# A change to a kernel

A Trainium2 kernel in raw Bass. Each change is traced through the code before it is run; then its result is given, and at the end why.

## The inputs

From the reference program:

~~~python
kernel_name = 'mk_conv_seq_d1_conv_nchw256_8cfa4f'
~~~

The reference program's inputs, by name, type and shape:

~~~text
x: float32 [8, 256, 64, 64]
L0_conv_ln_w: float32 [256]
L0_conv_ln_b: float32 [256]
L0_conv_in_proj_w: float32 [1160, 256]
L0_conv_conv_w: float32 [640, 1, 3, 3]
L0_conv_conv_b: float32 [640]
L0_conv_A_log: float32 [8]
L0_conv_D: float32 [8]
L0_conv_dt_bias: float32 [8]
L0_conv_rms_w: float32 [512]
L0_conv_out_proj_w: float32 [256, 512]
~~~

## The kernel

This version passes the check below. Parts that the changes do not touch are left out, as marked.

~~~python
import numpy as np
from concourse import mybir
from concourse.alu_op_type import AluOpType as ALU
F32 = mybir.dt.float32
BF16 = mybir.dt.bfloat16
F16 = mybir.dt.float16
ACT = mybir.ActivationFunctionType
P = 128
B, DIM, IMG = 8, 256, 64
DINNER, DSTATE, HEADS = 512, 64, 8
HD = DINNER // HEADS
KT = DIM // P
UT = (DINNER + 2 * DSTATE) // P
XT = DINNER // P
DPROJ = 2 * DINNER + 2 * DSTATE + HEADS
ROWS = 8
TOK = ROWS * IMG
CH = TOK // P
GPB = IMG // ROWS
GROUPS = B * GPB
PAD = IMG + 2
EPS = 1e-5
CONSTS = 25
TAPS = 9
VT = (0, 1, 2)
AT = (3, 4)
PIECES = 3
XSCALE, YSCALE = 64.0, 32.0
WMAX = 1024.0
TINY = 1e-30
SPLIT = ((0, 0), (0, 1), (1, 0))
NEVER = -2.0 ** 100
PER = dict(
    mean_done=1, var_done=1, u_done=UT, z_done=CH, dt_done=1, decay_done=1, xt_done=CH, gb_done=CH, d_done=CH,
    ydiag_done=CH, yoff_done=CH, state_done=CH, yt_done=CH, o_done=2,
    centered=1, xc_scaled=1, xn_hi=1, z_biased=CH, dt_biased=1, dt_ready=1, da_ready=1, xdt_ready=CH, dx_ready=CH,
    gb_ready=CH, yoff_scaled=CH, m_ready=CH, y_summed=CH, yn_ready=CH, s_ready=CH, out_ready=2,
    conv_step=TAPS * len(VT), tap_made=TAPS * len(AT), tap_added=(TAPS - 1) * len(AT),
    xn_ready=1, acs_done=1, acs_hi=1, acs_rest=1, acs_mid=1, acs_lo=1, yd_added=CH, xd_ready=CH, s_decayed=CH, y_gated=CH,
    squared=1, lnvar=1, rstd_ready=1, u_ready=UT, top_halo=1, bottom_halo=UT, dt_abs=1, dt_exp=1, dt_log=1,
    dec_ready=1, e_ready=CH, ss_ready=CH, rms_log=CH, rms_ready=CH, yt_hi=CH, ynt_ready=CH, z_ready=CH, conv_ready=UT + 1,
)
class At:
    def __init__(self, j, i):
        self.j, self.i = j, i
    def __add__(self, k):
        return At(self.j + k, self.i)
    def __sub__(self, k):
        return At(self.j - k, self.i)
    @property
    def known(self):
        return self.j + GPB * self.i if isinstance(self.i, int) else None
    @property
    def exists(self):
        return self.known is None or 0 <= self.known < GROUPS
J0 = 5
LOOPS = (GROUPS - GPB) // GPB
LAST = GROUPS + 2
def steps(eng, body):
    for j in range(-1, J0):
        body(At(j, 0))
    with eng.Fori(0, LOOPS) as i:
        for j in range(J0, J0 + GPB):
            body(At(j, i))
    for j in range(J0, J0 + LAST - (J0 + GPB * LOOPS) + 1):
        body(At(j, LOOPS))
def build(nc, x, w_in, ln_w, ln_b, conv_w, conv_b, conv_bc, a_log, d_skip, dt_bias, rms_w, w_out, out):
    from contextlib import ExitStack
    with ExitStack() as ctx:
        def sb(name, shape, dt=F32):
            return ctx.enter_context(nc.sbuf_tensor(name, [P, *shape], dt))
        sem = {k: ctx.enter_context(nc.semaphore(k)) for k in PER}
        dma = {k: [ctx.enter_context(nc.semaphore(f"{k}{r}")) for r in range(2)]
               for k in ("x_loaded", "xr_loaded", "out_stored", "hi_placed", "mid_placed", "lo_placed")}
        w_loaded = ctx.enter_context(nc.semaphore("w_loaded"))
        const_ready = ctx.enter_context(nc.semaphore("const_ready"))
        w_scaled = ctx.enter_context(nc.semaphore("w_scaled"))
        bias_done = ctx.enter_context(nc.semaphore("bias_done"))
        w_peak = ctx.enter_context(nc.semaphore("w_peak"))
        w_peak_moved = ctx.enter_context(nc.semaphore("w_peak_moved"))
        w_step = ctx.enter_context(nc.semaphore("w_step"))
        bias_ready = ctx.enter_context(nc.semaphore("bias_ready"))
        a_exp = ctx.enter_context(nc.semaphore("a_exp"))
        def bank(name, n=1):
            return ctx.enter_context(nc.psum_tensor(name, [P, n, 512], F32))
# ... lines 86 to 99 left out
        mean_w, ones, ident, tri, after = (sb(n, [P]) for n in ("mean_w", "ones", "ident", "tri", "after"))
# ... lines 101 to 106 left out
        pr = sb("pr", [2, len(AT), ROWS, IMG])
# ... lines 108 to 133 left out
        def count(name, n, k=None):
            per = PER[name]
            k = per - 1 if k is None else k
            if n.known is not None:
                return n.known * per + k + 1 if n.known >= 0 else 0
            assert n.j >= 0, (name, n.j)
            return n.i * (GPB * per) + (n.j * per + k + 1)
        def chunk(n, c):
            return (n + c // CH, c % CH)
        def landed(n):
            if n.known is not None and n.known < 0:
                return 0
            return n.i * (GPB // 2 * 16) + 16 * (n.j // 2 + 1)
        def transferred(n):
            if n.known is not None:
                return max(n.known + 1, 0) * 16
            return n.i * (GPB * 16) + (n.j + 1) * 16
        def heads(ap, w=HD):
            return ap.rearrange("p (h d) -> p h d", h=HEADS)
        def per_head(ap, w=HD, rows=P):
            return ap.unsqueeze(2).to_broadcast([rows, HEADS, w])
        U, O, Z = (lambda m: ("u", 0, m, "u_ready")), (lambda m: ("o", -3, m, "out_ready")), (
            lambda c: ("z", -1, c, "z_biased"))
        ACS = ("acs", -1, 0, "acs_rest")
        MEAN, VAR = ("mean", 1, 0, "centered"), ("var", 1, 0, "lnvar")
        FILL = [([Z(0)], [MEAN, Z(1)]), ([U(0), U(1)], [U(2), VAR]), ([U(3), Z(2)], [U(4), ACS]),
                ([Z(3)], [O(0), O(1)])]
        BIG = [use for pair in FILL for half in pair for use in half]
        NBIG = len(BIG)
        where = {(b[0], b[2]): q for q, b in enumerate(BIG)}
        def big_bank(t, what, part=0):
            return (t.j * NBIG + where[what, part]) % 2
# ... lines 166 to 180 left out
        def _(sp):
            for dst, src in ((w_raw, w_in), (wo_raw, w_out), (lnw_sb, ln_w), (lnb_sb, ln_b), (cw_sb, conv_w),
                             (cb_sb, conv_b), (rms_sb, rms_w), (alog_sb, a_log), (dsk_sb, d_skip),
                             (dtb_sb, dt_bias)):
                sp.dma_start(dst if dst in (w_raw, wo_raw) else dst[:], src).then_inc(w_loaded, 16)
            sp.dma_start(cbc_sb[0:DSTATE, :], conv_bc).then_inc(w_loaded, 16)
            def image(dram, n):
                g = n.j % GPB
                return dram[n.i + n.j // GPB, :, :, g * TOK:(g + 1) * TOK]
            def load(n):
                if n.exists:
                    sp.wait_ge(sem["centered"], count("centered", n - 2))
                    sp.dma_start(xb[:, n.j % 2], image(x, n)).then_inc(dma["x_loaded"][n.j % 2], 16)
            def step(t):
                if t.known == -1:
                    load(t + 1)
                load(t + 2)
                n = t - 2
                if n.exists:
                    sp.wait_ge(dma["out_stored"][(n - 2).j % 2], landed(n - 2))
                    sp.dma_start(xr[:, n.j % 2], image(x, n)).then_inc(dma["xr_loaded"][n.j % 2], 16)
                n = t - 1
                if n.exists:
                    for name, ready, a in (("hi_placed", "acs_hi", 0), ("mid_placed", "acs_mid", 1),
                                           ("lo_placed", "acs_lo", 2)):
                        sp.wait_ge(sem[ready], count(ready, n))
                        for side in range(2):
                            sp.dma_start(sums[a * HEADS:(a + 1) * HEADS, side, n.j % 2, :],
                                         pieces[0:HEADS, a, :]).then_inc(dma[name][side], 16)
                n = t - 3
                if n.exists:
                    sp.wait_ge(sem["out_ready"], count("out_ready", n))
                    sp.dma_start(image(out, n), xr[:, n.j % 2]).then_inc(dma["out_stored"][n.j % 2], 16)
            steps(sp, step)
            for stored in dma["out_stored"]:
                sp.wait_ge(stored, GROUPS // 2 * 16)
        @block.tensor
        def _(pe):
# ... lines 219 to 236 left out
            def mean(t):
                n = t + 1
                if n.exists:
                    pe.wait_ge(dma["x_loaded"][n.j % 2], landed(n))
                    big_free(pe, t, "mean")
                    for k in range(KT):
                        last = pe.matmul(big[:, big_bank(t, "mean"), :], mean_w[:], xb[:, n.j % 2, k, :],
                                         start=k == 0, stop=k == KT - 1)
                    last.then_inc(sem["mean_done"], 1)
            def var(t):
                n = t + 1
                if n.exists:
                    pe.wait_ge(sem["squared"], count("squared", n))
                    big_free(pe, t, "var")
                    for k in range(KT):
                        last = pe.matmul(big[:, big_bank(t, "var"), :], mean_w[:], sq[:, k, :],
                                         start=k == 0, stop=k == KT - 1)
                    last.then_inc(sem["var_done"], 1)
            def project_u(t, m):
                if t.exists:
                    if m == 0:
                        pe.wait_ge(sem["xn_ready"], count("xn_ready", t))
                    big_free(pe, t, "u", m)
                    for i, (a, b) in enumerate(SPLIT):
                        for k in range(KT):
                            last = pe.matmul(big[:, big_bank(t, "u", m), :],
                                             w_sb[:, a, k, DINNER + m * P:DINNER + (m + 1) * P],
                                             xn[:, t.j % 4, b, k, :],
                                             start=i + k == 0, stop=i == len(SPLIT) - 1 and k == KT - 1)
                    last.then_inc(sem["u_done"], 1)
            def project_z(t, c):
                n = t - 1
                if n.exists:
                    big_free(pe, t, "z", c)
                    for i, (a, b) in enumerate(SPLIT):
                        for k in range(KT):
                            last = pe.matmul(big[:, big_bank(t, "z", c), :],
                                             xn[:, n.j % 4, b, k, c * P:(c + 1) * P], w_sb[:, a, k, 0:DINNER],
                                             start=i + k == 0, stop=i == len(SPLIT) - 1 and k == KT - 1)
                    last.then_inc(sem["z_done"], 1)
# ... lines 277 to 289 left out
            def decays(t):
                n = t - 1
                if n.exists:
                    pe.wait_ge(sem["da_ready"], count("da_ready", n))
                    pe.wait_ge(sem["dt_biased"], count("dt_biased", n))
                    pe.wait_ge(sem["gb_ready"], count("gb_ready", *chunk(t - 2, -1)))
                    for k, w in enumerate((tri, after, ones)):
                        last = pe.matmul(sm[:, 0, 32 * k:32 * k + 32], w[:],
                                         da[:, n.j % 2], start=True, stop=True)
                    last.then_inc(sem["decay_done"], 1)
            def running_sum(t):
                n = t - 1
                if n.exists:
                    big_free(pe, t, "acs")
                    for c in range(CH):
                        last = pe.matmul(big[0:HEADS, big_bank(t, "acs"), c * P:(c + 1) * P],
                                         da[:, n.j % 2, c, :], tri[:], start=True, stop=True)
                    last.then_inc(sem["acs_done"], 1)
            def project_out(t, m):
                n = t - 3
                if n.exists:
                    if m == 0:
                        pe.wait_ge(sem["ynt_ready"], count("ynt_ready", n))
                    big_free(pe, t, "o", m)
                    for i, (a, b) in enumerate(SPLIT):
                        for k in range(XT):
                            last = pe.matmul(big[:, big_bank(t, "o", m), :], wo_sb[:, a, k, m * P:(m + 1) * P],
                                             ynt[:, b, k, :],
                                             start=i + k == 0, stop=i == len(SPLIT) - 1 and k == XT - 1)
                    last.then_inc(sem["o_done"], 1)
# ... lines 320 to 352 left out
            def off(t, c):
                n, k = chunk(t - 2, c - 1)
                if not n.exists:
                    return
                start = n.j % GPB == 0 and k == 0
                pe.wait_ge(sem["s_ready"], count("s_ready", *chunk(n, k - 1)))
                s = zeros if start else st[:, (k - 1) % 2]
                pe.matmul(yops[:, 0, :], ct[0:DSTATE, n.j % 2, k * P:(k + 1) * P], s[0:DSTATE, :],
                          start=True, stop=True).then_inc(sem["yoff_done"], 1)
            def diag(t, c):
                n, k = chunk(t - 2, c - 1)
                if not n.exists:
                    return
                pe.wait_ge(sem["m_ready"], count("m_ready", n, k))
                pe.wait_ge(sem["y_summed"], count("y_summed", *chunk(n, k - 1)))
                for h in range(HEADS):
                    last = pe.matmul(ydps[:, 0, h * HD:(h + 1) * HD], em[:, k % 2, h, :],
                                     xdt[:, k % 2, h * HD:(h + 1) * HD], start=True, stop=True)
                last.then_inc(sem["ydiag_done"], 1)
            def state(t, c):
                n, k = chunk(t - 2, c - 1)
                if not n.exists:
                    return
                pe.wait_ge(sem["xd_ready"], count("xd_ready", n, k))
                pe.wait_ge(sem["yoff_scaled"], count("yoff_scaled", n, k))
                pe.matmul(yops[0:DSTATE, 0, :], btok[:, k % 2, :], xd[:, k % 2, :],
                          start=True, stop=True).then_inc(sem["state_done"], 1)
# ... lines 380 to 392 left out
            def fill(t, uses):
                for what, _, part, _ in uses:
                    if what in ("mean", "var", "acs"):
                        {"mean": mean, "var": var, "acs": running_sum}[what](t)
                    else:
                        {"u": project_u, "o": project_out, "z": project_z}[what](t, part)
            def step(t):
                for c in range(CH):
                    off(t, c - 1)
                    fill(t, FILL[c][0])
                    if c == 1:
                        decays(t)
                    diag(t, c - 1)
                    first(t, c - 1)
                    state(t, c - 1)
                    fill(t, FILL[c][1])
                    if c == CH - 1:
                        project_dt(t)
                    turn(t, c - 1)
            steps(pe, step)
        @block.scalar
        def _(act):
# ... lines 415 to 418 left out
            def square(t):
                n = t + 1
                if n.exists:
                    act.wait_ge(sem["centered"], count("centered", n))
                    act.wait_ge(sem["var_done"], count("var_done", n - 1))
                    act.activation(sq[:], xc[:], ACT.Square).then_inc(sem["squared"], 1)
            def rstd_of(t):
                n = t + 1
                if n.exists:
                    act.wait_ge(sem["var_done"], count("var_done", n))
                    act.wait_ge(sem["xc_scaled"], count("xc_scaled", n - 1))
                    act.activation(rstd[:], big[:, big_bank(t, "var"), :], ACT.Ln,
                                   bias=EPS / XSCALE ** 2, scale=1.0 / XSCALE ** 2).then_inc(sem["lnvar"], 1)
                    act.wait_ge(sem["lnvar"], count("lnvar", n))
                    act.activation(rstd[:], rstd[:], ACT.Exp, scale=-0.5).then_inc(sem["rstd_ready"], 1)
            def xn_upper(t):
                n = t + 1
                if n.exists:
                    act.wait_ge(sem["xc_scaled"], count("xc_scaled", n))
                    act.wait_ge(sem["z_done"], count("z_done", n - 4))
                    act.activation(xn[:, n.j % 4, 0], xc[:], ACT.Copy).then_inc(sem["xn_hi"], 1)
            def top(t):
                n = t
                if n.exists:
                    act.wait_ge(sem["conv_step"], count("conv_step", n - 2))
                    act.wait_ge(sem["u_ready"], count("u_ready", n - 1))
                    dst = u[:, n.j % 2, :, 0, 1:IMG + 1]
                    if n.j % GPB == 0:
                        src = zeros[:, 0:UT * IMG].rearrange("p (m w) -> p m w", m=UT)
                    else:
                        src = u[:, (n.j - 1) % 2, :, ROWS, 1:IMG + 1]
                    act.activation(dst, src, ACT.Copy).then_inc(sem["top_halo"], 1)
            def u_rows(t, m):
                n = t
                if n.exists:
                    act.wait_ge(sem["u_done"], count("u_done", n, m))
                if (n - 1).exists:
                    dst = u[:, (n.j - 1) % 2, m, ROWS + 1, 1:IMG + 1]
                    if n.j % GPB == 0:
                        i = act.activation(dst, zeros[:, 0:IMG], ACT.Copy)
                    else:
                        i = act.activation(dst, big[:, big_bank(t, "u", m), 0:IMG], ACT.Identity,
                                           bias=ubias[:, m:m + 1])
                    i.then_inc(sem["bottom_halo"], 1)
                elif n.known == 0:
                    act.activation(junk[:, 0:IMG], zeros[:, 0:IMG], ACT.Copy).then_inc(sem["bottom_halo"], 1)
                    if m < UT - 1:
                        act.wait_ge(sem["bottom_halo"], count("bottom_halo", n, m))
                if n.exists:
                    act.activation(u[:, n.j % 2, m, 1:ROWS + 1, 1:IMG + 1],
                                   big[:, big_bank(t, "u", m), :].rearrange("p (r w) -> p r w", r=ROWS),
                                   ACT.Identity, bias=ubias[:, m:m + 1]).then_inc(sem["u_ready"], 1)
            def softplus(t):
                n = t
                if n.exists:
                    act.wait_ge(sem["dt_biased"], count("dt_biased", n))
                    v, a = dtv[:, n.j % 4], dta[:, n.j % 4]
                    act.activation(a, v, ACT.Abs).then_inc(sem["dt_abs"], 1)
                    act.wait_ge(sem["dt_abs"], count("dt_abs", n))
                    act.activation(a, a, ACT.Exp, scale=-1.0).then_inc(sem["dt_exp"], 1)
                    act.wait_ge(sem["dt_exp"], count("dt_exp", n))
                    act.activation(a, a, ACT.Ln, bias=1.0).then_inc(sem["dt_log"], 1)
            def decays(t):
                n = t - 1
                if n.exists:
                    act.wait_ge(sem["decay_done"], count("decay_done", n))
                    act.activation(dec[:, n.j % 4].rearrange("p k c h -> p (k c h)"), sm[:, 0, 0:96],
                                   ACT.Exp).then_inc(sem["dec_ready"], 1)
            def split_hi(t):
                n = t - 1
                if n.exists:
                    act.wait_ge(sem["acs_done"], count("acs_done", n))
                    for placed in dma["hi_placed"]:
                        act.wait_ge(placed, transferred(n - 1))
                    act.wait_ge(sem["d_done"], count("d_done", n - 2))
                    act.activation(pieces[0:HEADS, 0, :], big[0:HEADS, big_bank(t, "acs"), :], ACT.Copy).then_inc(
                        sem["acs_hi"], 1)
            def split_mid(t):
                n = t - 1
                if n.exists:
                    act.wait_ge(sem["acs_rest"], count("acs_rest", n))
                    for placed in dma["mid_placed"]:
                        act.wait_ge(placed, transferred(n - 1))
                    act.activation(pieces[0:HEADS, 1, :], rest[0:HEADS, :], ACT.Copy).then_inc(sem["acs_mid"], 1)
            def small(t, c):
                n, k = chunk(t - 2, c)
                if n.exists:
                    act.wait_ge(sem["gb_done"], count("gb_done", n, k))
                    act.wait_ge(sem["m_ready"], count("m_ready", *chunk(n, k - 2)))
                    act.wait_ge(sem["state_done"], count("state_done", *chunk(n, k - 2)))
                    act.activation(gm_btok[:, k % 2, :], sm[:, 0, 0:P + DSTATE], ACT.Copy).then_inc(
                        sem["gb_ready"], 1)
            def exps(t, c):
                n, k = chunk(t - 2, c)
                if n.exists:
                    act.wait_ge(sem["d_done"], count("d_done", n, k))
                    act.wait_ge(sem["ydiag_done"], count("ydiag_done", *chunk(n, k - 2)))
                    act.activation(em[:, k % 2].rearrange("p h q -> p (h q)"),
                                   dps[:].rearrange("p k q -> p (k q)"), ACT.Exp).then_inc(sem["e_ready"], 1)
            def rms_of(t, c):
                n, k = chunk(t - 2, c - 2)
                if n.exists:
                    act.wait_ge(sem["y_gated"], count("y_gated", n, k))
                    act.wait_ge(sem["yn_ready"], count("yn_ready", *chunk(n, k - 2)))
                    act.wait_ge(sem["ss_ready"], count("ss_ready", *chunk(n, k - 1)))
                    act.activation(junk[:], yb[:, k, :], ACT.Square,
                                   accum_out=rms[:, k % 2, 0:1]).then_inc(sem["ss_ready"], 1)
                    act.wait_ge(sem["ss_ready"], count("ss_ready", n, k))
                    act.activation(rms[:, k % 2, 1:2], rms[:, k % 2, 0:1], ACT.Ln,
                                   bias=EPS / YSCALE ** 2, scale=1.0 / (DINNER * YSCALE ** 2)).then_inc(sem["rms_log"], 1)
                    act.wait_ge(sem["rms_log"], count("rms_log", n, k))
                    act.activation(rms[:, k % 2, 2:3], rms[:, k % 2, 1:2], ACT.Exp, scale=-0.5).then_inc(
                        sem["rms_ready"], 1)
            def normalise(t, c):
                n, k = chunk(t - 2, c - 2)
                if n.exists:
                    act.wait_ge(sem["rms_ready"], count("rms_ready", n, k))
                    act.activation(yb[:, k, :], yb[:, k, :], ACT.Copy, scale=rms[:, k % 2, 2:3]).then_inc(
                        sem["yn_ready"], 1)
            def turned(t, c):
                n, k = chunk(t - 2, c - 3)
                if n.exists:
                    act.wait_ge(sem["yt_done"], count("yt_done", n, k))
                    if k == 0:
                        act.wait_ge(sem["o_done"], count("o_done", n - 1))
                    act.activation(ynt[:, 0, :, k * P:(k + 1) * P],
                                   tps[:, 0, :].rearrange("p (j q) -> p j q", j=XT),
                                   ACT.Copy).then_inc(sem["yt_hi"], 1)
            def silu_x(t, tiles):
                n = t - 2
                if not n.exists:
                    return
                act.wait_ge(sem["yoff_done"], count("yoff_done", n - 2))
                for m in tiles:
                    if m in VT:
                        act.wait_ge(sem["conv_step"], count("conv_step", n, (TAPS - 1) * len(VT) + m))
                    else:
                        act.wait_ge(sem["tap_added"], count("tap_added", n))
                    act.activation(xs[:, n.j % 2, m, :], acc[:, m].rearrange("p r w -> p (r w)"), ACT.Silu,
                                   bias=cb_sb[:, m:m + 1]).then_inc(sem["conv_ready"], 1)
            def silu_bc(t):
                n = t - 2
                if not n.exists:
                    return
                act.wait_ge(sem["tap_added"], count("tap_added", n))
                for dst, rows, bias in ((bt, slice(0, DSTATE), cb_sb[0:DSTATE, XT:UT]),
                                        (ct, slice(DSTATE, P), cb_sb[DSTATE:P, XT:UT])):
                    act.activation(dst[0:DSTATE, n.j % 2, :], acc[rows, XT].rearrange("p r w -> p (r w)"),
                                   ACT.Silu, bias=cbc_sb[0:DSTATE, :] if dst is ct else bias).then_inc(
                                       sem["conv_ready"], 1)
            def silu_z(t, c):
                n = t - 2
                if n.exists:
                    act.wait_ge(sem["z_biased"], count("z_biased", n, c))
                    act.activation(z[:, n.j % 2, c, :], z[:, n.j % 2, c, :], ACT.Silu,
                                   scale=unscale[:, 0:1]).then_inc(sem["z_ready"], 1)
            def taps(t, lo, hi):
                n = t - 1
                if not n.exists:
                    return
                for q in range(lo, hi):
                    tap, a = divmod(q, len(AT))
                    m = AT[a]
                    dy, dx_ = divmod(tap, 3)
                    if q == 0:
                        act.wait_ge(sem["top_halo"], count("top_halo", n))
                        act.wait_ge(sem["u_ready"], count("u_ready", n))
                        act.wait_ge(sem["conv_ready"], count("conv_ready", n - 1))
                    if dy == 2 and dx_ == 0:
                        act.wait_ge(sem["bottom_halo"], count("bottom_halo", n + 1, m))
                    if tap > 2:
                        act.wait_ge(sem["tap_added"], count("tap_added", n, q - 3 * len(AT)))
                    elif tap:
                        act.wait_ge(sem["tap_added"], count("tap_added", n - 1))
                    dst = pr[:, tap % 2, a] if tap else acc[:, m]
                    act.activation(dst, u[:, n.j % 2, m, dy:dy + ROWS, dx_:dx_ + IMG], ACT.Copy,
                                   scale=cw_sb[:, m, tap:tap + 1]).then_inc(sem["tap_made"], 1)
            def step(t):
                for c in range(CH):
                    if c:
                        turned(t, c - 1)
                    rms_of(t, c - 1)
                    normalise(t, c - 1)
                    if c == 3:
                        xn_upper(t)
                    if c == 0:
                        softplus(t - 1)
                        turned(t, c - 1)
                        for k in range(CH):
                            silu_z(t, k)
                        silu_x(t, range(XT))
                        silu_bc(t)
                        act.preload_act_table_set("natural_log_exp_and_others")
                    if c == 1:
                        decays(t)
                    for what, _, part, _ in FILL[c][0]:
                        if what == "u":
                            if part == 0:
                                top(t)
                            u_rows(t, part)
                    exps(t, c - 1)
                    small(t, c - 1)
                    if c == 3:
                        split_mid(t)
                    taps(t, *((0, 0), (3, 5), (7, 11), (13, 15))[c])
                    for what, _, part, _ in FILL[c][1]:
                        if what == "u":
                            u_rows(t, part)
                        if what == "var":
                            rstd_of(t)
                        if what == "acs":
                            split_hi(t)
                    taps(t, *((0, 3), (5, 7), (11, 13), (15, 18))[c])
                    if c == 0:
                        square(t)
            steps(act, step)
        @block.vector
        def _(dve):
            dve.wait_ge(w_loaded, 16 * 11)
            for k in range(KT):
                i = dve.tensor_copy(lnb_bc[:, k, :], lnb_sb[:, k:k + 1].to_broadcast([P, P]))
            i.then_inc(w_scaled, 1)
            dve.wait_ge(bias_done, 2)
            for k in range(KT):
                i = dve.tensor_scalar(w_raw[:, k, :], w_raw[:, k, :], lnw_sb[:, k:k + 1], None, ALU.mult)
            i.then_inc(w_scaled, 1)
            for k in range(XT):
                i = dve.tensor_scalar(wo_raw[:, k, :], wo_raw[:, k, :], rms_sb[:, k:k + 1], None, ALU.mult)
            i.then_inc(w_scaled, 1)
            dve.tensor_copy(ubias[:], sm[:, 0, 0:UT]).then_inc(bias_ready, 1)
            dve.tensor_copy(zbias[:], ydps[:, 0, :]).then_inc(bias_ready, 1)
            dve.tensor_tensor(dtbias[:], dtb_sb[:], yops[:, 0, 0:HEADS], ALU.add).then_inc(bias_ready, 1)
            dve.wait_ge(w_scaled, 3)
            for p, (lo, hi) in enumerate(((0, after_w), (after_w, after_wo))):
                for a, op in enumerate((ALU.max, ALU.min)):
                    dve.tensor_reduce(peak[:, a, p:p + 1], room[:, lo:hi], mybir.AxisListType.X, op).then_inc(
                        w_peak, 1)
            dve.wait_ge(w_peak, 4)
            dve.scalar_tensor_tensor(peak[:, 2, :], peak[:, 1, :], -1.0, peak[:, 0, :], ALU.mult, ALU.max).then_inc(
                w_peak, 1)
            dve.wait_ge(w_peak_moved, 1)
            dve.tensor_reduce(peaks[0:2, 0:1], sm[0:2, 0, 0:P], mybir.AxisListType.X, ALU.max).then_inc(w_peak, 1)
            dve.wait_ge(w_peak, 6)
            dve.tensor_scalar(peaks[0:2, 1:3], ident[0:2, 0:2], peaks[0:2, 0:1], None, ALU.mult).then_inc(w_peak, 1)
            dve.wait_ge(w_peak_moved, 2)
            dve.tensor_scalar(wscale[:, 0], sm[:, 0, 0:2], 1.0 / WMAX, TINY, ALU.mult, ALU.max).then_inc(w_step, 1)
            dve.wait_ge(w_step, 1)
            dve.reciprocal(wscale[:, 1], wscale[:, 0]).then_inc(w_step, 1)
            dve.wait_ge(w_step, 2)
            for p, by in enumerate((XSCALE, YSCALE)):
                i = dve.tensor_scalar(scale[:, p:p + 1], wscale[:, 1, p:p + 1], by, None, ALU.mult)
            i.then_inc(w_step, 1)
            dve.wait_ge(w_step, 3)
            dve.reciprocal(unscale[:], scale[:]).then_inc(w_step, 1)
            dve.wait_ge(w_step, 4)
            for p, (raw, dst) in enumerate(((w_raw, w_sb), (wo_raw, wo_sb))):
                dve.tensor_scalar(raw, raw, wscale[:, 1, p:p + 1], None, ALU.mult).then_inc(w_step, 1)
                dve.wait_ge(w_step, 5 + 3 * p)
                dve.tensor_copy(dst[:, 0], raw).then_inc(w_step, 1)
                dve.wait_ge(w_step, 6 + 3 * p)
                dve.tensor_tensor(dst[:, 1], raw, dst[:, 0], ALU.subtract).then_inc(w_step, 1)
            dve.tensor_scalar(ubias[:], ubias[:], scale[:, 0:1], None, ALU.mult).then_inc(w_step, 1)
            dve.tensor_scalar(zbias[:], zbias[:], scale[:, 0:1], None, ALU.mult).then_inc(w_step, 1)
            dve.tensor_scalar(cw_sb[:].rearrange("p m a -> p (m a)"), cw_sb[:].rearrange("p m a -> p (m a)"),
                              unscale[:, 0:1], None, ALU.mult).then_inc(w_step, 1)
            dve.wait_ge(w_step, 13)
            dve.wait_ge(a_exp, 1)
            dve.tensor_scalar(a_sb[:], a_sb[:], -1.0, None, ALU.mult).then_inc(bias_ready, 1)
            dve.wait_ge(bias_ready, 4)
            dve.nop().then_inc(w_scaled, 1)
            dve.wait_ge(const_ready, CONSTS)
            def center(t):
                n = t + 1
                if n.exists:
                    dve.wait_ge(sem["mean_done"], count("mean_done", n))
                    dve.wait_ge(sem["xn_ready"], count("xn_ready", n - 1))
                    dve.tensor_tensor(xc[:], xb[:, n.j % 2],
                                      big[:, big_bank(t, "mean"), :].unsqueeze(1).to_broadcast([P, KT, TOK]),
                                      ALU.subtract).then_inc(sem["centered"], 1)
            def z_bias(t, c):
                n = t - 1
                if n.exists:
                    dve.wait_ge(sem["z_done"], count("z_done", n, c))
                    dve.wait_ge(sem["y_gated"], count("y_gated", n - 2, c))
                    dve.tensor_tensor(z[:, n.j % 2, c, :], big[:, big_bank(t, "z", c), :], zbias[:],
                                      ALU.add).then_inc(sem["z_biased"], 1)
            def dt_bias_add(t):
                n = t
                if n.exists:
                    dve.wait_ge(sem["dt_done"], count("dt_done", n))
                    dve.scalar_tensor_tensor(dtv[:, n.j % 4], sm[:, 0, 0:32].rearrange("p (c h) -> p c h", c=CH),
                                             unscale[:, 0:1],
                                             dtbias[:].unsqueeze(1).to_broadcast([P, CH, HEADS]),
                                             ALU.mult, ALU.add).then_inc(sem["dt_biased"], 1)
            def dt_end(t):
                n = t
                if n.exists:
                    dve.wait_ge(sem["dt_log"], count("dt_log", n))
                    dve.scalar_tensor_tensor(dt[:, n.j % 4], dtv[:, n.j % 4], 0.0, dta[:, n.j % 4],
                                             ALU.max, ALU.add).then_inc(sem["dt_ready"], 1)
                    dve.wait_ge(sem["dt_ready"], count("dt_ready", n))
                    dve.tensor_tensor(da[:, n.j % 2], dt[:, n.j % 4],
                                      a_sb[:].unsqueeze(1).to_broadcast([P, CH, HEADS]),
                                      ALU.mult).then_inc(sem["da_ready"], 1)
            def x_tokens(t, c):
                n, k = chunk(t - 2, c)
                if n.exists:
                    dve.wait_ge(sem["xt_done"], count("xt_done", n, k))
                    dve.wait_ge(sem["xd_ready"], count("xd_ready", *chunk(n, k - 2)))
                    dve.wait_ge(sem["ydiag_done"], count("ydiag_done", *chunk(n, k - 2)))
                    dve.tensor_tensor(heads(xdt[:, k % 2, :]), heads(tps[:, 0, :]),
                                      per_head(dt[:, n.j % 4, k, :]), ALU.mult).then_inc(sem["xdt_ready"], 1)
                    dve.wait_ge(sem["yd_added"], count("yd_added", *chunk(n, k - 2)))
                    dve.tensor_tensor(heads(dx[:, k % 2, :]), heads(tps[:, 0, :]), per_head(dsk_sb[:]),
                                      ALU.mult).then_inc(sem["dx_ready"], 1)
            def masked(t, c):
                n, k = chunk(t - 2, c)
                if n.exists:
                    dve.wait_ge(sem["e_ready"], count("e_ready", n, k))
                    dve.wait_ge(sem["gb_ready"], count("gb_ready", n, k))
                    dve.tensor_tensor(em[:, k % 2], em[:, k % 2],
                                      gm[:, k % 2, :].unsqueeze(1).to_broadcast([P, HEADS, P]),
                                      ALU.mult).then_inc(sem["m_ready"], 1)
            def off_scale(t, c):
                n, k = chunk(t - 2, c - 1)
                if n.exists:
                    dve.wait_ge(sem["yoff_done"], count("yoff_done", n, k))
                    dve.wait_ge(sem["yt_done"], count("yt_done", *chunk(n, k - 4)))
                    dve.tensor_tensor(heads(yb[:, k, :]), heads(yops[:, 0, :]),
                                      per_head(dec[:, n.j % 4, 0, k, :]), ALU.mult).then_inc(sem["yoff_scaled"], 1)
            def sum_y(t, c):
                n, k = chunk(t - 2, c - 1)
                if n.exists:
                    dve.wait_ge(sem["ydiag_done"], count("ydiag_done", n, k))
                    dve.wait_ge(sem["yoff_scaled"], count("yoff_scaled", n, k))
                    dve.tensor_tensor(yb[:, k, :], yb[:, k, :], ydps[:, 0, :],
                                      ALU.add).then_inc(sem["y_summed"], 1)
            def split_rest(t):
                n = t - 1
                if n.exists:
                    dve.wait_ge(sem["acs_hi"], count("acs_hi", n))
                    dve.tensor_tensor(rest[0:HEADS, :], big[0:HEADS, big_bank(t, "acs"), :],
                                      pieces[0:HEADS, 0, :], ALU.subtract).then_inc(sem["acs_rest"], 1)
            def split_lo(t):
                n = t - 1
                if n.exists:
                    dve.wait_ge(sem["acs_mid"], count("acs_mid", n))
                    for placed in dma["lo_placed"]:
                        dve.wait_ge(placed, transferred(n - 1))
                    dve.tensor_tensor(pieces[0:HEADS, 2, :], rest[0:HEADS, :], pieces[0:HEADS, 1, :],
                                      ALU.subtract).then_inc(sem["acs_lo"], 1)
            def new_state(t, c):
                n, k = chunk(t - 2, c - 1)
                if n.exists:
                    dve.wait_ge(sem["state_done"], count("state_done", n, k))
                    dve.wait_ge(sem["s_decayed"], count("s_decayed", n, k))
                    dve.tensor_tensor(st[0:DSTATE, k % 2, :], sd[0:DSTATE, :], yops[0:DSTATE, 0, :],
                                      ALU.add).then_inc(sem["s_ready"], 1)
            def turned_rest(t, c):
                n, k = chunk(t - 2, c - 3)
                if n.exists:
                    dve.wait_ge(sem["yt_hi"], count("yt_hi", n, k))
                    tok = slice(k * P, (k + 1) * P)
                    dve.tensor_tensor(ynt[:, 1, :, tok], tps[:, 0, :].rearrange("p (j q) -> p j q", j=XT),
                                      ynt[:, 0, :, tok], ALU.subtract).then_inc(sem["ynt_ready"], 1)
            def finish(t, m):
                n = t - 3
                if n.exists:
                    dve.wait_ge(sem["o_done"], count("o_done", n, m))
                    if m == 0:
                        dve.wait_ge(dma["xr_loaded"][n.j % 2], landed(n))
                    dve.scalar_tensor_tensor(xr[:, n.j % 2, m, :], big[:, big_bank(t, "o", m), :],
                                             unscale[:, 1:2], xr[:, n.j % 2, m, :],
                                             ALU.mult, ALU.add).then_inc(sem["out_ready"], 1)
            def convolve(t, lo, hi):
                n = t - 1
                if not n.exists:
                    return
                for q in range(lo, hi):
                    tap, m = divmod(q, len(VT))
                    m = VT[m]
                    dy, dx_ = divmod(tap, 3)
                    if q == 0:
                        dve.wait_ge(sem["top_halo"], count("top_halo", n))
                        dve.wait_ge(sem["u_ready"], count("u_ready", n))
                    if dy == 2 and dx_ == 0:
                        dve.wait_ge(sem["bottom_halo"], count("bottom_halo", n + 1, m))
                    src = u[:, n.j % 2, m, dy:dy + ROWS, dx_:dx_ + IMG]
                    w = cw_sb[:, m, tap:tap + 1]
                    if tap:
                        dve.wait_ge(sem["conv_step"], count("conv_step", n, q - len(VT)))
                    else:
                        dve.wait_ge(sem["conv_ready"], count("conv_ready", n - 1, m))
                    if tap:
                        i = dve.scalar_tensor_tensor(acc[:, m], src, w, acc[:, m], ALU.mult, ALU.add)
                    else:
                        i = dve.tensor_scalar(acc[:, m], src, w, None, ALU.mult)
                    i.then_inc(sem["conv_step"], 1)
            def step(t):
                for c in range(CH):
                    off_scale(t, c - 1)
                    turned_rest(t, c - 1)
                    if c != 1:
                        z_bias(t, c)
                    convolve(t, *((0, 0), (3, 7), (11, 13), (18, 21))[c])
                    sum_y(t, c - 1)
                    x_tokens(t, c - 1)
                    new_state(t, c - 1)
                    if c == 0:
                        dt_end(t - 1)
                        center(t)
                        z_bias(t, 1)
                    convolve(t, *((0, 2), (7, 9), (13, 16), (21, 23))[c])
                    if c == 2:
                        split_rest(t)
                    if c == 3:
                        split_lo(t)
                        finish(t, 0)
                        convolve(t, 23, 25)
                        finish(t, 1)
                        dt_bias_add(t)
                    masked(t, c - 1)
                    convolve(t, *((2, 3), (9, 11), (16, 18), (25, 27))[c])
            steps(dve, step)
        @block.gpsimd
        def _(pool):
            pool.memset(mean_w[:], 1.0 / DIM).then_inc(const_ready, 1)
            pool.memset(ones[:], 1.0).then_inc(const_ready, 1)
            pool.memset(zeros[:], 0.0).then_inc(const_ready, 1)
            pool.memset(u[:], 0.0).then_inc(const_ready, 1)
            for c in (ident, tri, after):
                last = pool.memset(c[:], 1.0)
            last.then_inc(const_ready, 1)
            pool.wait_ge(const_ready, 5)
            pool.affine_select(out=ident[:], in_=ident[:], compare_op=ALU.is_equal, fill=0.0, base=0,
                               pattern=[[-1, P]], channel_multiplier=1).then_inc(const_ready, 1)
            pool.affine_select(out=tri[:], in_=tri[:], compare_op=ALU.is_ge, fill=0.0, base=0,
                               pattern=[[1, P]], channel_multiplier=-1).then_inc(const_ready, 1)
            pool.affine_select(out=after[:], in_=after[:], compare_op=ALU.is_gt, fill=0.0, base=0,
                               pattern=[[-1, P]], channel_multiplier=1).then_inc(const_ready, 1)
            pool.memset(yb[:], 0.0).then_inc(const_ready, 1)
            pool.wait_ge(const_ready, 9)
            pool.memset(junk[:], 0.0).then_inc(const_ready, 1)
            pool.memset(sums[:, 0], 1.0).then_inc(const_ready, 1)
            pool.memset(sums[:, 1], NEVER).then_inc(const_ready, 1)
            pool.memset(of_head_s[:], NEVER).then_inc(const_ready, 1)
            pool.memset(of_head_q[:], 0.0).then_inc(const_ready, 1)
            pool.wait_ge(const_ready, 14)
            def select(tile, compare_op, fill, base, pattern):
                pool.affine_select(out=tile, in_=tile, compare_op=compare_op, fill=fill, base=base,
                                   pattern=pattern, channel_multiplier=1).then_inc(const_ready, 1)
            taken = PIECES * HEADS
            by_token, by_head = [[0, 2 * CH], [-1, P]], [[0, HEADS], [-1, P]]
            select(sums[:, 0].rearrange("p k (c q) -> p (k c) q", q=P), ALU.is_equal, 0.0, 0, by_token)
            select(sums[:, 1].rearrange("p k (c q) -> p (k c) q", q=P), ALU.is_gt, 0.0, -taken, by_token)
            select(of_head_s[:], ALU.is_gt, 0.0, 0, by_head)
            select(of_head_q[:], ALU.not_equal, 1.0, -taken, by_head)
            pool.wait_ge(const_ready, 18)
            select(of_head_s[:], ALU.is_ge, 0.0, -taken, [[0, HEADS], [0, P]])
            for a in range(PIECES):
                pool.wait_ge(const_ready, 19 + 2 * a)
                select(of_head_s[:], ALU.not_equal, -1.0, -HEADS * a, [[-1, HEADS], [0, P]])
                select(of_head_q[:], ALU.not_equal, 1.0, -HEADS * a, [[-1, HEADS], [0, P]])
            pool.wait_ge(const_ready, CONSTS)
            pool.wait_ge(w_loaded, 16 * 11)
            def product(out_, a, b, name, op=ALU.mult):
                pool.tensor_tensor(out_, a, b, op).then_inc(sem[name], 1)
            def norm(t):
                n = t + 1
                if n.exists:
                    pool.wait_ge(sem["rstd_ready"], count("rstd_ready", n))
                    product(xc[:], xc[:], rstd[:].unsqueeze(1).to_broadcast([P, KT, TOK]), "xc_scaled")
            def xn_lower(t):
                n = t + 1
                if n.exists:
                    pool.wait_ge(sem["xn_hi"], count("xn_hi", n))
                    product(xn[:, n.j % 4, 1], xc[:], xn[:, n.j % 4, 0], "xn_ready", ALU.subtract)
            def skip(t, c):
                n, k = chunk(t - 2, c - 1)
                if n.exists:
                    pool.wait_ge(sem["y_summed"], count("y_summed", n, k))
                    product(yb[:, k, :], yb[:, k, :], dx[:, k % 2, :], "yd_added", ALU.add)
            def decayed_x(t, c):
                n, k = chunk(t - 2, c)
                if n.exists:
                    pool.wait_ge(sem["xdt_ready"], count("xdt_ready", n, k))
                    pool.wait_ge(sem["state_done"], count("state_done", *chunk(n, k - 2)))
                    product(heads(xd[:, k % 2, :]), heads(xdt[:, k % 2, :]), per_head(dec[:, n.j % 4, 1, k, :]),
                            "xd_ready")
            def decayed_state(t, c):
                n, k = chunk(t - 2, c - 1)
                if n.exists:
                    pool.wait_ge(sem["s_ready"], count("s_ready", *chunk(n, k - 1)))
                    start = n.j % GPB == 0 and k == 0
                    s = zeros[0:DSTATE, :] if start else st[0:DSTATE, (k - 1) % 2, :]
                    product(heads(sd[0:DSTATE, :]), heads(s), per_head(dec[0:DSTATE, n.j % 4, 2, k, :], rows=DSTATE),
                            "s_decayed")
            def gate(t, c):
                n, k = chunk(t - 2, c - 1)
                if n.exists:
                    pool.wait_ge(sem["yd_added"], count("yd_added", n, k))
                    pool.wait_ge(sem["z_ready"], count("z_ready", n, k))
                    product(yb[:, k, :], yb[:, k, :], z[:, n.j % 2, k, :], "y_gated")
            def add_taps(t, lo, hi):
                n = t - 1
                if n.exists:
                    for q in range(lo, hi):
                        tap, a = divmod(q, len(AT))
                        pool.wait_ge(sem["tap_made"], count("tap_made", n, q + len(AT)))
                        if tap:
                            pool.wait_ge(sem["tap_added"], count("tap_added", n, q - len(AT)))
                        product(acc[:, AT[a]], acc[:, AT[a]], pr[:, (tap + 1) % 2, a], "tap_added", ALU.add)
            def step(t):
                for c in range(CH):
                    decayed_state(t, c - 1)
                    if c == 0:
                        xn_lower(t - 1)
                    add_taps(t, *((0, 0), (0, 2), (5, 7), (9, 12))[c])
                    skip(t, c - 1)
                    if c == 2:
                        norm(t)
                    decayed_x(t, c - 1)
                    gate(t, c - 1)
                    add_taps(t, *((0, 0), (2, 5), (7, 9), (12, 16))[c])
            steps(pool, step)
def kernel(x, L0_conv_ln_w, L0_conv_ln_b, L0_conv_in_proj_w, L0_conv_conv_w, L0_conv_conv_b, L0_conv_A_log,
           L0_conv_D, L0_conv_dt_bias, L0_conv_rms_w, L0_conv_out_proj_w):
    import concourse.bacc as bacc
    from concourse.bass_utils import run_bass_kernel_spmd
    def rows(a, n):
        a = np.asarray(a)
        return np.ascontiguousarray(np.moveaxis(a.reshape(n, P, *a.shape[1:]), 0, 1))
    def everywhere(a):
        return np.ascontiguousarray(np.broadcast_to(np.asarray(a), (P, a.shape[0])))
    xv = np.ascontiguousarray(np.asarray(x).reshape(B, KT, P, IMG * IMG).transpose(0, 2, 1, 3))
    arrays = {
        "x": xv,
        "w_in": rows(np.asarray(L0_conv_in_proj_w).T, KT),
        "ln_w": rows(L0_conv_ln_w, KT), "ln_b": rows(L0_conv_ln_b, KT),
        "conv_w": rows(np.asarray(L0_conv_conv_w).reshape(UT * P, TAPS), UT), "conv_b": rows(L0_conv_conv_b, UT),
        "conv_bc": np.ascontiguousarray(np.asarray(L0_conv_conv_b)[-DSTATE:, None]),
        "a_log": everywhere(L0_conv_A_log), "d_skip": everywhere(L0_conv_D),
        "dt_bias": everywhere(L0_conv_dt_bias),
        "rms_w": rows(L0_conv_rms_w, XT), "w_out": rows(np.asarray(L0_conv_out_proj_w).T, XT),
    }
    nc = bacc.Bacc("TRN2", target_bir_lowering=False, num_devices=1)
    args = [nc.dram_tensor(f"in_{k}", a.shape, mybir.dt.from_np(a.dtype), kind="ExternalInput").ap()
            for k, a in arrays.items()]
    out = nc.dram_tensor("out", xv.shape, F32, kind="ExternalOutput").ap()
    build(nc, *args, out)
    r = run_bass_kernel_spmd(nc, [{f"in_{k}": a for k, a in arrays.items()}], core_ids=[0])
    got = r.results[0]["out"]
    return np.ascontiguousarray(got.transpose(0, 2, 1, 3)).reshape(B, DIM, IMG, IMG)
~~~

## The check

Each version is built for the chip and then run in the instruction-level simulator with its race detector on. The run must end, and the outputs must be finite and agree with the reference within bounds. A version can fail by a data race, a semaphore race, a deadlock, NaN or inf, wrong values, a read of memory that it has not written, or a refusal by the build. The simulator fills memory that was never written with NaN and refuses most reads of bytes that still belong to an earlier tile.

## Change 1, to the kernel above

~~~diff
--- before.py
+++ after.py
@@ -620,7 +620,7 @@
                     small(t, c - 1)
                     if c == 3:
                         split_mid(t)
-                    taps(t, *((0, 0), (3, 5), (7, 11), (13, 15))[c])
+                    taps(t, *((0, 0), (2, 5), (7, 11), (13, 15))[c])
                     for what, _, part, _ in FILL[c][1]:
                         if what == "u":
                             u_rows(t, part)
@@ -750,7 +750,7 @@
                 n, k = chunk(t - 2, c - 1)
                 if n.exists:
                     dve.wait_ge(sem["ydiag_done"], count("ydiag_done", n, k))
-                    dve.wait_ge(sem["yoff_scaled"], count("yoff_scaled", n, k))
+                    dve.wait_ge(sem["yd_added"], count("yd_added", n, k))
                     dve.tensor_tensor(yb[:, k, :], yb[:, k, :], ydps[:, 0, :],
                                       ALU.add).then_inc(sem["y_summed"], 1)
             def split_rest(t):
@@ -828,7 +828,7 @@
                         dt_end(t - 1)
                         center(t)
                         z_bias(t, 1)
-                    convolve(t, *((0, 2), (7, 9), (13, 16), (21, 23))[c])
+                    convolve(t, *((0, 3), (7, 9), (13, 16), (21, 23))[c])
                     if c == 2:
                         split_rest(t)
                     if c == 3:
@@ -838,7 +838,7 @@
                         finish(t, 1)
                         dt_bias_add(t)
                     masked(t, c - 1)
-                    convolve(t, *((2, 3), (9, 11), (16, 18), (25, 27))[c])
+                    convolve(t, *((0, 0), (9, 11), (16, 18), (25, 27))[c])
             steps(dve, step)
         @block.gpsimd
         def _(pool):
@@ -896,7 +896,7 @@
             def skip(t, c):
                 n, k = chunk(t - 2, c - 1)
                 if n.exists:
-                    pool.wait_ge(sem["y_summed"], count("y_summed", n, k))
+                    pool.wait_ge(sem["yoff_scaled"], count("yoff_scaled", n, k))
                     product(yb[:, k, :], yb[:, k, :], dx[:, k % 2, :], "yd_added", ALU.add)
             def decayed_x(t, c):
                 n, k = chunk(t - 2, c)
@@ -916,7 +916,7 @@
             def gate(t, c):
                 n, k = chunk(t - 2, c - 1)
                 if n.exists:
-                    pool.wait_ge(sem["yd_added"], count("yd_added", n, k))
+                    pool.wait_ge(sem["y_summed"], count("y_summed", n, k))
                     pool.wait_ge(sem["z_ready"], count("z_ready", n, k))
                     product(yb[:, k, :], yb[:, k, :], z[:, n.j % 2, k, :], "y_gated")
             def add_taps(t, lo, hi):
@@ -930,16 +930,16 @@
                         product(acc[:, AT[a]], acc[:, AT[a]], pr[:, (tap + 1) % 2, a], "tap_added", ALU.add)
             def step(t):
                 for c in range(CH):
+                    skip(t, c - 1)
                     decayed_state(t, c - 1)
                     if c == 0:
                         xn_lower(t - 1)
-                    add_taps(t, *((0, 0), (0, 2), (5, 7), (9, 12))[c])
-                    skip(t, c - 1)
+                    add_taps(t, *((0, 0), (0, 3), (5, 7), (9, 12))[c])
+                    gate(t, c - 1)
                     if c == 2:
                         norm(t)
                     decayed_x(t, c - 1)
-                    gate(t, c - 1)
-                    add_taps(t, *((0, 0), (2, 5), (7, 9), (12, 16))[c])
+                    add_taps(t, *((0, 0), (3, 5), (7, 9), (12, 16))[c])
             steps(pool, step)
 def kernel(x, L0_conv_ln_w, L0_conv_ln_b, L0_conv_in_proj_w, L0_conv_conv_w, L0_conv_conv_b, L0_conv_A_log,
            L0_conv_D, L0_conv_dt_bias, L0_conv_rms_w, L0_conv_out_proj_w):
~~~

### Trace

1. The diff in order.
 - ACT `step`: the first `taps` tuple at c=1 goes from `(3, 5)` to `(2, 5)`. It touches `pr`, `acc`, `u` and `tap_made`.
 - DVE `sum_y`: the wait on `yoff_scaled` becomes a wait on `yd_added`. It touches `yb` and `ydps`.
 - DVE `step`: `convolve` at c=0 becomes `(0, 3)` before `masked` and `(0, 0)` after it. It touches `acc`, `conv_step`.
 - Pool `skip`: it waits on `yoff_scaled` instead of `y_summed`. It touches `yb`, `dx`, `yd_added`.
 - Pool `gate`: it waits on `y_summed` instead of `yd_added`.
 - Pool `step`: `skip` goes first, `gate` goes before `norm` and `decayed_x`, and the add_taps ranges at c=1 become `(0, 3)` and `(3, 5)`.

2. The chain on `yb[:, k, :]`. `off_scale` writes it and increments `yoff_scaled`. `skip` waits for that, adds `dx` and increments `yd_added`. `sum_y` waits for `ydiag_done` and `yd_added`, adds `ydps` and increments `y_summed`. `gate` waits for `y_summed` and `z_ready`. Is the removed `yoff_scaled` wait in `sum_y` still covered? `yd_added` for (n, k) follows `skip`, which waited for `yoff_scaled` of (n, k), so the order is carried through. `gate` reads `skip`'s result across Pool cores, and `y_summed` comes after `yd_added`, so that is a real semaphore path. The sum is the same three terms in another order.

3. Does `skip` still see `dx[:, k % 2]`? No printed line of `skip` waits for `dx_ready`. `x_tokens(t, c - 1)` writes chunk c-1 in DVE step c. `off_scale(t, c - 1)` handles chunk c-2, so chunk k has its `dx` written at c=k+1 and its `yoff_scaled` at c=k+2. The Trainium skill's page on the TensorE lists the VectorE queue as strict FIFO, and `off_scale`'s increment is attached to the later instruction. Between the two also stand `masked` of chunk k and further DVE instructions. The write therefore precedes the increment. Reuse of the `dx` slot waits for `yd_added` of k-2, which still marks the end of the read in `skip`.

4. PSUM reuse: `diag` waits for `y_summed` of k-1 before it overwrites `ydps`, and `sum_y` is still the reader of `ydps`. `state` waits for `yoff_scaled`, still made by `off_scale`. Both hold.

5. Can the new DVE-to-Pool wait close a cycle? DVE at step c, in `sum_y` of chunk c-2, needs Pool's `skip` at the top of Pool step c. Before that stands Pool step c-1, which holds among others `gate` of chunk c-3 (`y_summed` from DVE step c-1), `decayed_x` of chunk c-2 (`xdt_ready` from DVE step c-1), and taps. For c=0 the previous Pool step ended with `add_taps` (12, 16), whose q=15 waits for tap_made k=17, made in ACT's c=3 `(15, 18)`. ACT's c=3 needs from DVE `acs_rest` (DVE c=2) and older `m_ready` values, nothing from the next step. ACT's `rms_of(t, c - 1)` needs `y_gated` of chunk c-3, made in Pool step c-1. No cycle appears in the printed lines. `big_free`, `first`, `project_dt` and `turn` are left out, so their waits stay unexamined.

6. `convolve`: c=0 now gives `(0, 3)` and then `(0, 0)`; c=1 starts with `(3, 7)`. All the ranges are 0-3, 3-7, 7-9, 9-11, 11-13, 13-16, 16-18, 18-21, 21-23, 23-25 and 25-27, each q once, 27 increments as `PER` says. Does q=2 ahead of `masked(t, -1)` wait for something behind `masked`? It waits for `conv_ready` of n-1 with m=2, from ACT's `silu_x`, which comes before `exps` and `small` in ACT's c=0. That order is sound.

7. `add_taps` on Pool: 0-3, 3-5, 5-7, 7-9, 9-12 and 12-16, each q once, 16 increments, as `PER` says.

8. ACT `taps`. The first tuple is `((0, 0), (2, 5), (7, 11), (13, 15))`, and the second, unchanged, is `((0, 3), (5, 7), (11, 13), (15, 18))`. In order: c=0 gives 0-3; c=1 gives 2-5 and then 5-7; c=2 gives 7-11 and 11-13; c=3 gives 13-15 and 15-18. Is q=2 issued twice? Yes: at c=0 as the last of `(0, 3)` and at c=1 as the first of `(2, 5)`. That is 19 increments of `tap_made` per tile against `tap_made=TAPS * len(AT)` = 18.

9. Tile n=0 by hand, counting `tap_made`. c=0: q=0 gives 1, q=1 gives 2, q=2 gives 3. c=1: q=2 again gives 4, q=3 gives 5, q=4 gives 6. For q=2, `divmod(2, 2)` gives tap=1, a=0, so `dst = pr[:, 1, 0]` both times. The only wait that the repeat meets is `elif tap: act.wait_ge(sem["tap_added"], count("tap_added", n - 1))`, and for n=0 that count is 0.

10. Pool's reader of that slot: q=0 in `add_taps` waits `count("tap_made", 0, 2)` = 3 and reads `pr[:, (0 + 1) % 2, 0]` = `pr[:, 1, 0]`. Value 3 is reached by the first q=2. The repeat needs no `tap_added` of tile 0, and Pool needs no value 4. Does anything else hold them apart? Between ACT's two writes stand c=0's `square`, then c=1's `decays`, `u_rows` and others. None of the printed ones waits for Pool's q=0 of this tile, whose `tap_added` is first awaited by ACT at q=6 (tap=3, `q - 3 * len(AT)` = 0). Pool meanwhile waits only for `tap_made`, plus `skip` and the chunk work, absent at n=0. Read and write of `pr[:, 1, 0]` are unordered. That the rewritten bytes are equal does not order them.

11. The shift does more. Pool q=1 waits for k=3, value 4, which should mean q=3 wrote `pr[:, 1, 1]`. Value 4 is now reached by the repeated q=2, and q=3 arrives at 5. So the read of `pr[:, 1, 1]` has no order with its first write. From there each wait in tile 0 is one short, and the surplus grows by one per tile: tile n's base is 18n while ACT has made 19n. By a middle tile such as 30 the surplus is 30, more than a whole tile's taps, so Pool is no longer held by `tap_made` at all, and the same holds at tile 63.

12. Which class? All increments of `tap_made` come from ACT in its strict FIFO order, so no wait can be met by increments from different unordered engines. Surplus increments only let `wait_ge` pass early, so this one brings no hang. With timing, `pr[:, 1, 1]` might be read before it is written or `acc` end wrong, but the unordered pair exists on every schedule and as early as the first tile.

13. Forecast: the reordered `yb` chain, the convolution split and Pool's ranges close by the semaphores named. The overlap of `(0, 3)` and `(2, 5)` on ACT does not. The first fault expected is a data race on `pr` between ACT and Pool in tile 0, ahead of NaN or wrong values.

Verdict before the run: it fails with a data race (chance of passing: 3 in 100).

### Result

The version failed with a data race.

~~~text
RaceCondition: Single-core race (core 0)
WRITE(pr) without proper synchronization with prior op READ(pr) which is Pool instruction #37, but this WRITE is only synchronized with Pool instructions through #36.
Prior Instruction I-12638 :  PL TensorTensor wait:S[tap_made]>=3 out=[dt.float32@acc_set+1536:[[2560, 128], [1, 512]]] in=[dt.float32@acc_set+1536:[[2560, 128], [1, 512]], dt.float32@pr_set+1024:[[2048, 128], [1, 512]]] op=AluOpType.add  update:S[tap_added]++1
Current Instruction I-5724 : ACT Activation wait:S[tap_added]>=0 out=[dt.float32@pr_set+1024:[[2048, 128], [1, 512]]] in=[dt.float32@u_set+1981:[[6600, 128], [66, 8], [1, 64]], 0, dt.float32@cw_sb_set+28:[[45, 128], [1, 1]], 0] func=ActivationFunctionType.Copy  update:S[tap_made]++1
~~~

## Trying a fix

Step 10 of the trace found it: the `READ(pr)` is Pool instruction #37, q=0's add waiting `tap_made`>=3; the ACT write waiting `tap_added`>=0 is the repeated q=2. Ending c=0's range at 2 removes the repeat and keeps the changed `(2, 5)`.

~~~diff
--- before.py
+++ after.py
@@ -629,5 +629,5 @@
                         if what == "acs":
                             split_hi(t)
-                    taps(t, *((0, 3), (5, 7), (11, 13), (15, 18))[c])
+                    taps(t, *((0, 2), (5, 7), (11, 13), (15, 18))[c])
                     if c == 0:
                         square(t)
~~~

ACT now issues every q from 0 to 17 once, so `tap_made` rises by 18 per tile and Pool's counts name the intended writes again. The new risk is Pool's q=0 waiting for ACT's c=1; the kernel's Pool q=1 already waited there. At c=1, ACT's q=2 to 4 need only older `tap_added` values, and q=6 needs Pool's q=0, so no cycle appears. The reordered `yb` chain, with left-out PE waits, remains the main doubt. Chance of passing: 88 in 100.

The patched version passed the check.

The run confirms that the repeat was the fault and shows no deadlock or second fault (the patched version was not run on a chip). The patch cures it with no added wait and keeps every line of the change. It moves one dependency: Pool's q=0 now needs a write from ACT's c=1, where it needed one from c=0. The `yb` reordering and the range moves passed together; none was tested alone.

## Why change 1 failed

The rule is the message's: a rewrite must be synchronized with the earlier read of the same bytes. Before the change each q was issued once, so the `tap_added` wait of tile n-1 guarded the slots at taps 1 and 2, and from tap 3 on the wait six q back did.

The early increments also leave a chip free to let Pool read unwritten or stale taps (not run).

The trace in hindsight. The forecast was right. Steps 8 to 10 decided it: the overlap, the increment numbers and the pair on `pr[:, 1, 0]` all match the message.

Step 10 says "Pool meanwhile waits only for `tap_made`"; Pool also waits for `xn_hi` in `xn_lower` and, from q=2, for `tap_added`. Neither orders the pair.

Step 1 lists `acc` among what the ACT range touches. The range `(2, 5)` holds taps 1 and 2 only, which write `pr`; `taps` writes `acc` only at tap 0.

Step 2 says that `gate` "reads `skip`'s result across Pool cores". It reads what `sum_y` on DVE wrote last, and `skip` and `gate` both cover all 128 partitions of `yb`, so each core meets only its own 16. The `y_summed` wait is needed for the DVE write.

Step 11 says Pool is "no longer held by `tap_made` at all" by tile 30. Its q=0 still needs 543, which ACT reaches in tile 28 (532 before it, 551 after). What is lost is any hold by tile 30's own taps.

Step 11's early release of `pr[:, 1, 1]` is a second effect of the same overlap; the patched version lacks it. Step 5 was open on left-out lines such as `big_free`; the pass settles its deadlock doubt, and the `yb` and `dx` doubts, for this check.

To carry over. When work items are moved between the slices of an unrolled step, list the slices of each engine in execution order and check that every index occurs once and that the increments per tile equal the constant used in the wait counts.
